# Slot times at which the next batch's activations are quantised within the attention pipeline

A Trainium2 kernel in Tile, reviewed for correctness before it was run.

## The reference

~~~python
import numpy as np
import jax
import jax.numpy as jnp
def _softmax(x, axis=-1):
    return jax.nn.softmax(x, axis=axis)
def _gelu(x):
    return jax.nn.gelu(x, approximate=True)
def _silu(x):
    return jax.nn.silu(x)
def _sigmoid(x):
    return jax.nn.sigmoid(x)
def _layernorm(x, axis=-1, eps=1e-05):
    m = jnp.mean(x, axis=axis, keepdims=True)
    v = jnp.var(x, axis=axis, keepdims=True)
    return (x - m) / jnp.sqrt(v + eps)
def _scatter_add(tgt, idx, src, axis=0):
    return tgt.at[idx].add(src)
def _segment_sum(src, seg, n):
    return jax.ops.segment_sum(src, seg, n)
kernel_name = 'mk_decoder_postln_d1_seqx_r4_c090d8'
def setup_inputs(seed: int=0):
    np.random.seed(seed)
    _w = jnp.asarray
    def _rec_inputs():
        import jax
        import jax.numpy as jnp
        _rk = jax.random.key(seed)
        x = -4.161e-06 + 1 * jax.random.normal(jax.random.fold_in(_rk, 1), (4, 512, 512), jnp.float32)
        _lenS = 512 - jax.random.randint(jax.random.fold_in(_rk, 7), (4,), 0, max(1, 512 // 4) + 1, jnp.int32)
        _lenS2 = 64 - jax.random.randint(jax.random.fold_in(_rk, 8), (4,), 0, max(1, 64 // 4) + 1, jnp.int32)
        _ctx_2048P = jax.random.normal(jax.random.fold_in(_rk, 11), (4, 16, 512), jnp.float32)
        _ctx_2048c = jax.random.dirichlet(jax.random.fold_in(_rk, 511), 0.3 * jnp.ones((16,), jnp.float32), (4, 64))
        _ctx_2048t = jnp.einsum('bsk,bkd->bsd', _ctx_2048c, _ctx_2048P)
        _ctx_2048t = _ctx_2048t * jax.lax.rsqrt(jnp.mean(jnp.square(_ctx_2048t)) + 1e-12) * 0.953939
        ctx_2048 = -0.000192764 + 0.999654 * (_ctx_2048t + 0.3 * jax.random.normal(jax.random.fold_in(_rk, 611), (4, 64, 512), jnp.float32))
        return (x, ctx_2048)
    x, ctx_2048 = _rec_inputs()
    def _L0_attn_setup():
        import jax, jax.numpy as jnp
        import numpy as np
        EMBED_DIM = 512
        NUM_HEADS = 32
        HEAD_DIM = EMBED_DIM // NUM_HEADS
        BATCH = 2
        SEQ_LEN = 512
        key = jax.random.key(seed)
        ks = jax.random.split(key, 5)
        scale = 1.0 / np.sqrt(EMBED_DIM)
        x = jax.random.normal(ks[0], (BATCH, SEQ_LEN, EMBED_DIM), dtype=jnp.float32)
        Wq = jax.random.normal(ks[1], (EMBED_DIM, EMBED_DIM), dtype=jnp.float32) * scale
        Wk = jax.random.normal(ks[2], (EMBED_DIM, EMBED_DIM), dtype=jnp.float32) * scale
        Wv = jax.random.normal(ks[3], (EMBED_DIM, EMBED_DIM), dtype=jnp.float32) * scale
        Wo = jax.random.normal(ks[4], (EMBED_DIM, EMBED_DIM), dtype=jnp.float32) * scale
        return {'x': x, 'Wq': Wq, 'Wk': Wk, 'Wv': Wv, 'Wo': Wo}
    _L0_attn_all = _L0_attn_setup()
    _L0_attn_in = {k: v for k, v in _L0_attn_all.items() if k in ('Wq', 'Wk', 'Wv', 'Wo')}
    del _L0_attn_all
    def _L0_xattn_setup():
        import jax, jax.numpy as jnp
        import numpy as np
        FP8_MAX = 448.0
        EPS = 1e-05
        def _fp8_roundtrip(x):
            return x.astype(jnp.float8_e4m3fn).astype(jnp.float32)
        def _div_clamp_fp8(x, scale):
            y = jnp.clip(x.astype(jnp.float32) / scale, -FP8_MAX, FP8_MAX)
            y = y.astype(jnp.bfloat16).astype(jnp.float32)
            return _fp8_roundtrip(y)
        def _ln(x, w, b):
            mu = jnp.mean(x, axis=-1, keepdims=True)
            var = jnp.mean(jnp.square(x - mu), axis=-1, keepdims=True)
            return (x - mu) * jax.lax.rsqrt(var + EPS) * w + b
        def _fp8_linear_pertensor(x, wq, w_scale, in_scale):
            xq = _div_clamp_fp8(x, in_scale)
            return jnp.einsum('bsi,oi->bso', xq * in_scale, wq) * w_scale
        def _gqa(q, k, v):
            scale = 1.0 / np.sqrt(q.shape[-1])
            scores = jnp.einsum('bsghd,btgd->bghst', q, k) * scale
            p = jax.nn.softmax(scores, axis=-1)
            return jnp.einsum('bghst,btgd->bsghd', p, v)
        key = jax.random.key(seed)
        ks = jax.random.split(key, 8)
        B, S, SC, H, NH, G, D = (2, 512, 128, 512, 16, 8, 128)
        def qw(k, out_f, in_f):
            w = jax.random.normal(k, (out_f, in_f), jnp.float32) * 0.02
            sc = jnp.max(jnp.abs(w)) / FP8_MAX
            return (_fp8_roundtrip(w / sc), sc.astype(jnp.float32))
        wq, wq_s = qw(ks[0], NH * D, H)
        wqx, wqx_s = qw(ks[1], NH * D, H)
        wk, wk_s = qw(ks[2], G * D, H)
        wv, wv_s = qw(ks[3], G * D, H)
        wproj, wp_s = qw(ks[4], H, 2 * NH * D)
        return {'hidden_states': jax.random.normal(ks[5], (B, S, H), jnp.float32), 'cond': jax.random.normal(ks[6], (B, SC, H), jnp.float32), 'ln_w': jnp.ones((H,), jnp.float32), 'ln_b': jnp.zeros((H,), jnp.float32), 'wq': wq, 'wq_scale': wq_s, 'q_in_scale': jnp.full((H,), 0.05, jnp.float32), 'wqx': wqx, 'wqx_scale': wqx_s, 'qx_in_scale': jnp.full((H,), 0.05, jnp.float32), 'wk': wk, 'wk_scale': wk_s, 'k_in_scale': jnp.full((H,), 0.05, jnp.float32), 'wv': wv, 'wv_scale': wv_s, 'v_in_scale': jnp.full((H,), 0.05, jnp.float32), 'w_kv_x': jax.random.normal(ks[7], (2 * G * D, H), jnp.float32) * 0.02, 'qln_w': jnp.ones((D,), jnp.float32), 'qln_b': jnp.zeros((D,), jnp.float32), 'kln_w': jnp.ones((D,), jnp.float32), 'kln_b': jnp.zeros((D,), jnp.float32), 'qxln_w': jnp.ones((D,), jnp.float32), 'qxln_b': jnp.zeros((D,), jnp.float32), 'kxln_w': jnp.ones((D,), jnp.float32), 'kxln_b': jnp.zeros((D,), jnp.float32), 'wproj': wproj, 'proj_w_scale': wp_s, 'proj_in_scale': jnp.asarray(0.05, jnp.float32), 'proj_smooth': jnp.full((2 * NH * D,), 0.05, jnp.float32)}
    _L0_xattn_all = _L0_xattn_setup()
    _L0_xattn_in = {k: v for k, v in _L0_xattn_all.items() if k in ('ln_w', 'ln_b', 'wq', 'wq_scale', 'q_in_scale', 'wqx', 'wqx_scale', 'qx_in_scale', 'wk', 'wk_scale', 'k_in_scale', 'wv', 'wv_scale', 'v_in_scale', 'w_kv_x', 'qln_w', 'qln_b', 'kln_w', 'kln_b', 'qxln_w', 'qxln_b', 'kxln_w', 'kxln_b', 'wproj', 'proj_w_scale', 'proj_in_scale', 'proj_smooth')}
    del _L0_xattn_all
    def _L0_ffn_setup():
        import jax, jax.numpy as jnp
        import numpy as np
        EPS = 1e-05
        def _quant_weight(w):
            scale = jnp.clip(jnp.mean(jnp.abs(w)), EPS, None)
            wq = jnp.clip(jnp.round(w / scale), -1.0, 1.0) * scale
            return w + jax.lax.stop_gradient(wq - w)
        def _quant_act(x):
            scale = 127.0 / jnp.clip(jnp.max(jnp.abs(x), axis=-1, keepdims=True), EPS, None)
            xq = jnp.clip(jnp.round(x * scale), -128.0, 127.0) / scale
            return x + jax.lax.stop_gradient(xq - x)
        def bitlinear(x, w):
            return jnp.einsum('btc,oc->bto', _quant_act(x), _quant_weight(w))
        key = jax.random.key(seed)
        k1, k2, k3 = jax.random.split(key, 3)
        B, T, C, F = (2, 1024, 512, 2048)
        x = jax.random.normal(k1, (B, T, C), dtype=jnp.float32)
        w_gate_up = jax.random.normal(k2, (2 * F, C), dtype=jnp.float32) * 0.02
        w_down = jax.random.normal(k3, (C, F), dtype=jnp.float32) * 0.02
        return {'x': x, 'w_gate_up': w_gate_up, 'w_down': w_down}
    _L0_ffn_all = _L0_ffn_setup()
    _L0_ffn_in = {k: v for k, v in _L0_ffn_all.items() if k in ('w_gate_up', 'w_down')}
    del _L0_ffn_all
    return {'x': x, 'ctx_2048': ctx_2048, 'L0_attn_Wq': _L0_attn_in['Wq'], 'L0_attn_Wk': _L0_attn_in['Wk'], 'L0_attn_Wv': _L0_attn_in['Wv'], 'L0_attn_Wo': _L0_attn_in['Wo'], 'L0_xattn_ln_w': _L0_xattn_in['ln_w'], 'L0_xattn_ln_b': _L0_xattn_in['ln_b'], 'L0_xattn_wq': _L0_xattn_in['wq'], 'L0_xattn_wq_scale': _L0_xattn_in['wq_scale'], 'L0_xattn_q_in_scale': _L0_xattn_in['q_in_scale'], 'L0_xattn_wqx': _L0_xattn_in['wqx'], 'L0_xattn_wqx_scale': _L0_xattn_in['wqx_scale'], 'L0_xattn_qx_in_scale': _L0_xattn_in['qx_in_scale'], 'L0_xattn_wk': _L0_xattn_in['wk'], 'L0_xattn_wk_scale': _L0_xattn_in['wk_scale'], 'L0_xattn_k_in_scale': _L0_xattn_in['k_in_scale'], 'L0_xattn_wv': _L0_xattn_in['wv'], 'L0_xattn_wv_scale': _L0_xattn_in['wv_scale'], 'L0_xattn_v_in_scale': _L0_xattn_in['v_in_scale'], 'L0_xattn_w_kv_x': _L0_xattn_in['w_kv_x'], 'L0_xattn_qln_w': _L0_xattn_in['qln_w'], 'L0_xattn_qln_b': _L0_xattn_in['qln_b'], 'L0_xattn_kln_w': _L0_xattn_in['kln_w'], 'L0_xattn_kln_b': _L0_xattn_in['kln_b'], 'L0_xattn_qxln_w': _L0_xattn_in['qxln_w'], 'L0_xattn_qxln_b': _L0_xattn_in['qxln_b'], 'L0_xattn_kxln_w': _L0_xattn_in['kxln_w'], 'L0_xattn_kxln_b': _L0_xattn_in['kxln_b'], 'L0_xattn_wproj': _L0_xattn_in['wproj'], 'L0_xattn_proj_w_scale': _L0_xattn_in['proj_w_scale'], 'L0_xattn_proj_in_scale': _L0_xattn_in['proj_in_scale'], 'L0_xattn_proj_smooth': _L0_xattn_in['proj_smooth'], 'L0_ffn_w_gate_up': _L0_ffn_in['w_gate_up'], 'L0_ffn_w_down': _L0_ffn_in['w_down']}
def reference(x, ctx_2048, L0_attn_Wq, L0_attn_Wk, L0_attn_Wv, L0_attn_Wo, L0_xattn_ln_w, L0_xattn_ln_b, L0_xattn_wq, L0_xattn_wq_scale, L0_xattn_q_in_scale, L0_xattn_wqx, L0_xattn_wqx_scale, L0_xattn_qx_in_scale, L0_xattn_wk, L0_xattn_wk_scale, L0_xattn_k_in_scale, L0_xattn_wv, L0_xattn_wv_scale, L0_xattn_v_in_scale, L0_xattn_w_kv_x, L0_xattn_qln_w, L0_xattn_qln_b, L0_xattn_kln_w, L0_xattn_kln_b, L0_xattn_qxln_w, L0_xattn_qxln_b, L0_xattn_kxln_w, L0_xattn_kxln_b, L0_xattn_wproj, L0_xattn_proj_w_scale, L0_xattn_proj_in_scale, L0_xattn_proj_smooth, L0_ffn_w_gate_up, L0_ffn_w_down):
    import jax
    import jax.numpy as jnp
    def _L0_attn_ref(x, Wq, Wk, Wv, Wo):
        import jax, jax.numpy as jnp
        import numpy as np
        EMBED_DIM = 512
        NUM_HEADS = 32
        HEAD_DIM = EMBED_DIM // NUM_HEADS
        BATCH = 2
        SEQ_LEN = 512
        q = jnp.einsum('bse,ef->bsf', x, Wq)
        k = jnp.einsum('bse,ef->bsf', x, Wk)
        v = jnp.einsum('bse,ef->bsf', x, Wv)
        qT = jnp.swapaxes(q, 1, 2)
        kT = jnp.swapaxes(k, 1, 2)
        vT = jnp.swapaxes(v, 1, 2)
        attn_scores = jnp.einsum('bes,bfs->bef', qT, kT) / np.sqrt(HEAD_DIM)
        attn_weights = jax.nn.softmax(attn_scores, axis=-1)
        attn_output = jnp.einsum('bef,bfs->bes', attn_weights, vT)
        attn_output = jnp.swapaxes(attn_output, 1, 2)
        return jnp.einsum('bse,ef->bsf', attn_output, Wo)
    def _L0_xattn_ref(hidden_states, cond, ln_w, ln_b, wq, wq_scale, q_in_scale, wqx, wqx_scale, qx_in_scale, wk, wk_scale, k_in_scale, wv, wv_scale, v_in_scale, w_kv_x, qln_w, qln_b, kln_w, kln_b, qxln_w, qxln_b, kxln_w, kxln_b, wproj, proj_w_scale, proj_in_scale, proj_smooth):
        import jax, jax.numpy as jnp
        import numpy as np
        FP8_MAX = 448.0
        EPS = 1e-05
        def _fp8_roundtrip(x):
            return x.astype(jnp.float8_e4m3fn).astype(jnp.float32)
        def _div_clamp_fp8(x, scale):
            y = jnp.clip(x.astype(jnp.float32) / scale, -FP8_MAX, FP8_MAX)
            y = y.astype(jnp.bfloat16).astype(jnp.float32)
            return _fp8_roundtrip(y)
        def _ln(x, w, b):
            mu = jnp.mean(x, axis=-1, keepdims=True)
            var = jnp.mean(jnp.square(x - mu), axis=-1, keepdims=True)
            return (x - mu) * jax.lax.rsqrt(var + EPS) * w + b
        def _fp8_linear_pertensor(x, wq, w_scale, in_scale):
            xq = _div_clamp_fp8(x, in_scale)
            return jnp.einsum('bsi,oi->bso', xq * in_scale, wq) * w_scale
        def _gqa(q, k, v):
            scale = 1.0 / np.sqrt(q.shape[-1])
            scores = jnp.einsum('bsghd,btgd->bghst', q, k) * scale
            p = jax.nn.softmax(scores, axis=-1)
            return jnp.einsum('bghst,btgd->bsghd', p, v)
        b, s, _ = hidden_states.shape
        sc = cond.shape[1]
        d = qln_w.shape[0]
        nh = wq.shape[0] // d
        g = wk.shape[0] // d
        hpg = nh // g
        ln_out = _ln(hidden_states, ln_w, ln_b)
        q = _fp8_linear_pertensor(ln_out, wq, wq_scale, q_in_scale).reshape(b, s, g, hpg, d)
        q = _ln(q, qln_w, qln_b)
        k = _fp8_linear_pertensor(ln_out, wk, wk_scale, k_in_scale).reshape(b, s, g, d)
        k = _ln(k, kln_w, kln_b)
        v = _fp8_linear_pertensor(ln_out, wv, wv_scale, v_in_scale).reshape(b, s, g, d)
        core = _gqa(q, k, v).reshape(b, s, nh * d)
        qx = _fp8_linear_pertensor(ln_out, wqx, wqx_scale, qx_in_scale).reshape(b, s, g, hpg, d)
        qx = _ln(qx, qxln_w, qxln_b)
        kvx = jnp.einsum('bsi,oi->bso', cond, w_kv_x)
        kx, vx = jnp.split(kvx, 2, axis=-1)
        kx = _ln(kx.reshape(b, sc, g, d), kxln_w, kxln_b)
        vx = vx.reshape(b, sc, g, d)
        xout = _gqa(qx, kx, vx).reshape(b, s, nh * d)
        cat = jnp.concatenate([core, xout], axis=-1)
        catq = _div_clamp_fp8(cat, proj_smooth)
        return jnp.einsum('bsi,oi->bso', catq, wproj) * (proj_in_scale * proj_w_scale)
    def _L0_ffn_ref(x, w_gate_up, w_down):
        import jax, jax.numpy as jnp
        import numpy as np
        EPS = 1e-05
        def _quant_weight(w):
            scale = jnp.clip(jnp.mean(jnp.abs(w)), EPS, None)
            wq = jnp.clip(jnp.round(w / scale), -1.0, 1.0) * scale
            return w + jax.lax.stop_gradient(wq - w)
        def _quant_act(x):
            scale = 127.0 / jnp.clip(jnp.max(jnp.abs(x), axis=-1, keepdims=True), EPS, None)
            xq = jnp.clip(jnp.round(x * scale), -128.0, 127.0) / scale
            return x + jax.lax.stop_gradient(xq - x)
        def bitlinear(x, w):
            return jnp.einsum('btc,oc->bto', _quant_act(x), _quant_weight(w))
        h = bitlinear(x, w_gate_up)
        a, b = jnp.split(h, 2, axis=-1)
        h = jax.nn.silu(a) * b
        return bitlinear(h, w_down)
    x = _layernorm(x + _L0_attn_ref(x, L0_attn_Wq, L0_attn_Wk, L0_attn_Wv, L0_attn_Wo), axis=-1)
    x = _layernorm(x + _L0_xattn_ref(x, ctx_2048, L0_xattn_ln_w, L0_xattn_ln_b, L0_xattn_wq, L0_xattn_wq_scale, L0_xattn_q_in_scale, L0_xattn_wqx, L0_xattn_wqx_scale, L0_xattn_qx_in_scale, L0_xattn_wk, L0_xattn_wk_scale, L0_xattn_k_in_scale, L0_xattn_wv, L0_xattn_wv_scale, L0_xattn_v_in_scale, L0_xattn_w_kv_x, L0_xattn_qln_w, L0_xattn_qln_b, L0_xattn_kln_w, L0_xattn_kln_b, L0_xattn_qxln_w, L0_xattn_qxln_b, L0_xattn_kxln_w, L0_xattn_kxln_b, L0_xattn_wproj, L0_xattn_proj_w_scale, L0_xattn_proj_in_scale, L0_xattn_proj_smooth), axis=-1)
    x = _layernorm(x + _L0_ffn_ref(x, L0_ffn_w_gate_up, L0_ffn_w_down), axis=-1)
    return x
_drawn_inputs = setup_inputs
def setup_inputs(seed=0):
    import zlib
    import numpy as np
    out = dict(_drawn_inputs(seed))
    spreads = {'L0_xattn_ln_w': (1.0, 0.588),
     'L0_xattn_ln_b': (0.0, 0.1),
     'L0_xattn_q_in_scale': (0.05000000074505806, 0.6),
     'L0_xattn_qx_in_scale': (0.05000000074505806, 0.6),
     'L0_xattn_k_in_scale': (0.05000000074505806, 0.6),
     'L0_xattn_v_in_scale': (0.05000000074505806, 0.6),
     'L0_xattn_qln_w': (1.0, 0.6),
     'L0_xattn_qln_b': (0.0, 0.8),
     'L0_xattn_kln_w': (1.0, 0.6),
     'L0_xattn_kln_b': (0.0, 0.8),
     'L0_xattn_qxln_w': (1.0, 0.6),
     'L0_xattn_qxln_b': (0.0, 0.621),
     'L0_xattn_kxln_w': (1.0, 0.6),
     'L0_xattn_kxln_b': (0.0, 0.8),
     'L0_xattn_proj_smooth': (0.05000000074505806, 0.2)}
    factors = {}
    for name, (base, spread) in spreads.items():
        noise = np.random.default_rng([zlib.crc32(name.encode()), seed]).standard_normal(out[name].shape)
        drawn = base * np.exp(spread * noise) if base else spread * noise
        out[name] = jnp.asarray(drawn.astype(out[name].dtype))
    for name, factor in factors.items():
        out[name] = (out[name] * factor).astype(out[name].dtype)
    return out
~~~

## The kernel before

This version read memory that it had not written, or went out of bounds:

~~~text
RuntimeError: Attempt to read data for sbuf tensor qa_5021 (id: 952) accessed memory that's potentially conflicting with
  - qa_1420 (line 153, id: 250)
~~~

Parts that the change does not touch are left out, as marked.

~~~python
import math
from contextlib import ExitStack
import concourse.bass as bass
import concourse.tile as tile
from concourse import mybir
from concourse._compat import with_exitstack
from concourse.masks import make_identity
F32 = mybir.dt.float32
BF16 = mybir.dt.bfloat16
I32 = mybir.dt.int32
U16 = mybir.dt.uint16
F32R = mybir.dt.float32r
AF = mybir.ActivationFunctionType
ALU = mybir.AluOpType
AX = mybir.AxisListType
PSUM = bass.MemoryType.PSUM
P = 128
B, S, C = 4, 512, 512
SC = 64
NT = B * S // P
TPB = S // P
KC = C // P
G, HPG, D = 8, 2, 128
NH = G * HPG
F = 2048
FC = F // P
EPS = 1e-5
RND = 1.5 * 2.0**23
LN_W, LN_B = 0, 4
IN_SCALE = 8
SMOOTH = 24
QLN_W, QLN_B, QXLN_W, QXLN_B, KLN_W, KLN_B, KXLN_W, KXLN_B = range(56, 64)
NPAR = 64
WQ_S, WQX_S, WK_S, WV_S, PW_S, PIN_S = range(6)
# ... lines 35 to 53 left out
):
    nc = tc.nc
    sm_scale = 1.0 / math.sqrt(D)
    GP = G // 2
    nc.scalar.preload_act_table_set("natural_log_exp_and_others")
    def pool_in(stack, name, bufs, **kw):
        return stack.enter_context(tc.tile_pool(name=name, bufs=bufs, **kw))
    L, R = dict(side="left", reuse_waits="tile"), dict(side="right", reuse_waits="tile")
# ... lines 62 to 65 left out
    ident = const.tile([P, P], F32, name="ident")
    make_identity(nc, ident)
    nhalf = const.tile([P, 8], F32, name="nhalf")
    nc.vector.memset(nhalf, -0.5)
    x1d = [keep.tile([P, C], F32, name=f"x1d{t}", tag=f"x1d{t}") for t in range(NT)]
    x2d = [keep.tile([P, C], F32, name=f"x2d{t}", tag=f"x2d{t}") for t in range(NT)]
    def load_x(b, src, queue=nc.gpsimd):
        xb = [xres.tile([P, C], F32, name="x", tag="x") for _ in range(TPB)]
# ... lines 74 to 76 left out
    def rstd_of(var, scale=1.0):
        n = var.shape[1]
        y = small.tile([P, n], F32, name="rstd", tag=f"rstd{n}")
# ... lines 80 to 82 left out
    def layernorm(tiles, dsts):
        n = len(tiles)
        st = small.tile([P, n, 6], F32, name="ln_st", tag=f"ln_st{n}")
        mv = small.tile([P, n, 2], F32, name="ln_mv", tag=f"ln_mv{n}")
# ... lines 87 to 97 left out
    par_t = const.tile([P, NPAR], F32, name="par_t")
    scal_t = const.tile([P, 6], F32, name="scal_t")
    inv_t = const.tile([P, SMOOTH + 2 * NH - IN_SCALE], F32, name="inv_t")
    psc_t = const.tile([P, 1], F32, name="psc_t")
    lsc_t = const.tile([P, 16], F32, name="lsc_t")
    qp_t = const.tile([P, 4], F32, name="qp_t")
    mag_t = const.tile([P, 48], F32, name="mag_t")
    tsc_t = const.tile([P, 2], F32, name="tsc_t")
    tinv_t = const.tile([P, 2], F32, name="tinv_t")
    rest_t = const.tile([P, 4 * G], F32, name="rest_t")
    flag_t = const.tile([P, 1], I32, name="flag_t")
    nrnd = const.tile([P, 1], F32, name="nrnd")
    nc.vector.memset(nrnd, -RND)
    ones = const.tile([P, P], F32, name="ones")
    nc.vector.memset(ones, 1.0)
    ident_h = const.tile([P, P], BF16, name="ident_h")
# ... lines 114 to 125 left out
    def fp8_quant(dst, parts, n):
        y = fqp.tile([P, n * S], BF16, name="fq_y", bufs=4)
        m = fqp.tile([P, n * S], BF16, name="fq_m")
# ... lines 129 to 135 left out
    def quantise_steps(xb, ps_pool, tag):
        qa, xh, lns = {}, [], []
        def normalise():
            xh.extend(hat.tile([P, C], F32, name="xh", tag="hat") for _ in range(TPB))
            layernorm(xb, xh)
        def turn(c):
            pt = ps_pool.tile([P, 4, P], F32, name="pt", tag=tag)
            for i in range(TPB):
                nc.tensor.transpose(pt[:, i, :], xh[i][:, c * P : (c + 1) * P], ident)
            ln = lnp.tile([P, S], F32, name="lnT")
# ... lines 146 to 150 left out
        def quantise(w, c0):
            if c0 == 0:
                qa[w] = quants.tile([P, KC, S], F32R, name="qa", tag="qa")
# ... lines 154 to 161 left out
    wl_d = {
        (gp, w, c): keep.tile([P, 2, C], F32, name="wl_d", tag=f"wl{gp}_{w}_{c}")
        for gp in range(GP) for w in range(3) for c in range(KC)
    }
    wb_d = [keep.tile([P, 8, C], BF16, name="wb_d", tag=f"wb{gp}") for gp in range(GP)]
    kx_d = {(pr, g): keep.tile([P, P], F32, name="kx_d", tag=f"kx{pr}_{g}") for pr in range(2) for g in range(G)}
    vx_d = {(pr, g): keep.tile([P, D], F32, name="vx_d", tag=f"vx{pr}_{g}") for pr in range(2) for g in range(G)}
# ... lines 169 to 175 left out
    w_q, w_k, w_vT, w_o = (wA.tile([P, KC, C], F32, name=n, tag=n) for n in ("wq1", "wk1", "wvT", "wo1"))
# ... lines 177 to 189 left out
    def act(name):
        return actA.tile([P, 4, C], F32, name=name, tag="act")
    def product(lhs, rhs, done, n=C):
        ps = psA.tile([P, C], F32, name="psA_", tag="psA")
# ... lines 194 to 196 left out
    class Feature:
# ... lines 198 to 208 left out
        def mirror(self, r):
            if r:
                pt = psAt.tile([P, 4, P], F32, name="ptA", tag="ptA")
# ... lines 212 to 216 left out
        def turn(self, i):
            if i == 0:
                self.xT = act("xT")
            pt = psAt.tile([P, 4, P], F32, name="ptA", tag="ptA")
# ... lines 221 to 231 left out
        def scores(self):
            self.a = act("a1")
            def softmax(e, ps):
                nm = small.tile([P, 1], F32, name="nm")
                rs = small.tile([P, 1], F32, name="rsum")
# ... lines 237 to 266 left out
    def prepare_linear(gp, w, c):
        gs = slice(2 * gp, 2 * gp + 2)
        r = prep.tile([P, 4, D], F32, name="wr", bufs=6)
# ... lines 270 to 278 left out
        mean = small.tile([P, m], F32, name="w_mean", tag=f"w_mean{m}")
# ... lines 280 to 284 left out
        d = prep.tile([P, 2, C], F32R, name="wd")
# ... lines 286 to 291 left out
    def prepare_proj(g, j):
        r = prep.tile([P, C], F32, name="wr", bufs=6)
        nc.sync.dma_start(r, wproj[g, :, j, :])
        yield
        d = prep.tile([P, C], BF16, name="wb")
# ... lines 297 to 301 left out
    def load_context(g):
        wkv.append(prep.tile([P, KC, 2 * D], F32, name="wkv"))
        nc.gpsimd.dma_start(wkv[-1], wkvx[g])
    def prepare_context(g):
# ... lines 306 to 308 left out
        for pr in range(2):
            ps = psA.tile([P, C], F32, name="psA_", tag="psA")
# ... lines 311 to 315 left out
            st = small.tile([P, 6], F32, name="kx_st")
            mv = small.tile([P, 2], F32, name="kx_mv")
# ... lines 318 to 320 left out
            kv = prep.tile([P, 2, D], F32, name="kv", bufs=4)
# ... lines 322 to 325 left out
    def turn_context():
        pt = psAt.tile([P, 4, P], F32, name="ptA", tag="ptA")
        for j, (pr, g, kv) in enumerate(turned):
            nc.tensor.transpose(pt[:, j, :], kv[:, 0, :], ident)
        kT = prep.tile([P, 4, P], F32, name="kxT", bufs=1)
# ... lines 331 to 338 left out
    def ternary_mean(w, n, j, i, at):
        r = prep.tile([P, C], F32, name="wr", bufs=6)
# ... lines 341 to 385 left out
    for pr in range(2):
        t = prep.tile([P, KC, 2, SC], F32, name="cT", tag=f"cT{pr}", bufs=1)
# ... lines 388 to 391 left out
    def turn_wv(c):
        pt = psAt.tile([P, 4, P], F32, name="ptA", tag="ptA")
# ... lines 394 to 434 left out
    for j, (lo, hi, count) in enumerate(((0, 32, 2 * F * C), (32, 48, F * C))):
        tot = small.tile([P, 1], F32, name="t_tot")
        nc.vector.tensor_reduce(tot, mag_t[:, lo:hi], AX.X, ALU.add)
        pm = psA.tile([P, C], F32, name="psA_", tag="psA")
# ... lines 439 to 441 left out
    tot = small.tile([P, 1], F32, name="t_tot")
    nc.vector.tensor_reduce(tot, rest_t, AX.X, ALU.add)
    pm = psA.tile([P, C], F32, name="psA_", tag="psA")
# ... lines 445 to 488 left out
    def statistics():
        while fresh:
            unit, w, i, ps = fresh.pop(0)
            n = 2 if w == 2 else 4
            stt = small.tile([P, n, 3], F32, name="qk_st", tag=f"qk_st{n}")
# ... lines 494 to 499 left out
    def scale():
        while unscaled:
            unit, w, n, ps, y = unscaled.pop(0)
            xn = (hat if n == 4 else hatk).tile([P, n, D], F32, name="xn", tag="hat")
# ... lines 504 to 518 left out
    def round_later(y, dst, due):
        n = y.shape[1]
        m = fqp.tile([P, n], BF16, name="fq_m")
# ... lines 522 to 529 left out
    class Unit:
# ... lines 531 to 537 left out
        def load_linear(self, w):
            ws = [wts.tile([P, 2, C], F32R, name="wl", tag="wl") for _ in range(KC)]
# ... lines 540 to 542 left out
        def linear(self, w, i):
# ... lines 544 to 549 left out
            ps = ps_mm.tile([P, C], F32, name="pl", tag="mm")
# ... lines 551 to 559 left out
            if w == 2:
                def copy():
                    self.val.append(vals.tile([P, 2 * D], F32, name="val"))
                    nc.scalar.copy(self.val[i], ps[:, 2 * D :])
                early.append(copy)
        def turn(self, w, j):
# ... lines 566 to 570 left out
            pt = ps_t.tile([P, 4, P], F32, name="pt", tag="pt")
            for i in range(TPB):
                nc.tensor.transpose(pt[:, i, :], self.xn[w][i][:, j, :], ident)
            def copy():
                t = qkp.tile([P, S], F32, name=name, tag=name, bufs=n)
# ... lines 576 to 580 left out
        def score(self, h, i):
            self.ps = ps_s.tile([P, S], F32, name="ps", tag="pt")
# ... lines 583 to 586 left out
            self.nm = small.tile([P, 1], F32, name="nm")
            nc.vector.tensor_reduce(self.nm, self.ps, AX.X, ALU.max, negate=True)
        def exponents(self):
            self.p = prob.tile([P, S], F32, name="p", tag="p")
            self.rs = small.tile([P, 1], F32, name="rsum")
# ... lines 592 to 595 left out
        def turn_score(self, i, p):
            if i == 0:
                self.pT = probT.tile([P, TPB, S], F32, name="pT")
            pt = ps_t.tile([P, 4, P], F32, name="pt", tag="pt")
            transpose4(pt, p, ident)
            nc.scalar.copy(self.pT[:, :, i * P : (i + 1) * P], pt)
        def value(self, h):
            po = ps_mm.tile([P, S], F32, name="po", tag="mm")
# ... lines 604 to 610 left out
        def finish(self, half, j, h, po):
            if h == 0:
                self.half[half] = fqp.tile([P, 2 * S], BF16, name="fq_y", bufs=4)
# ... lines 614 to 616 left out
            if h == 1:
                q = catq.tile([P, 2, S], BF16 if parts == 1 else F32R, name="cq")
                round_later(y, q.rearrange("p h s -> p (h s)"), 1)
                self.cq[j, half] = q
        def load_context(self, j):
            g = 2 * self.gp + j
            pr, bh = self.b // 2, (self.b % 2) * SC
            self.kx[j] = cross.tile([P, SC], F32, name="kxT")
            nc.sync.dma_start(self.kx[j], kx_d[pr, g][:, bh : bh + SC])
            self.vx[j] = cross.tile([P, D], F32, name="vx")
            for h in range(HPG):
                nc.sync.dma_start(self.vx[j][h * SC : (h + 1) * SC, :], vx_d[pr, g][bh : bh + SC, :])
        def context_scores(self, j):
            ps = ps_s.tile([P, TPB, HPG, SC], F32, name="psx", tag="pt")
            for i in range(TPB):
                for h in range(HPG):
                    nc.tensor.matmul(
                        ps[:, i, h, :], lhsT=self.qxT[2 * j + h][:, i * P : (i + 1) * P],
                        rhs=self.kx[j], start=True, stop=True,
                    )
            mx = small.tile([P, TPB * HPG], F32, name="mx")
            rs = small.tile([P, TPB * HPG], F32, name="rsx")
            ps3 = ps.rearrange("p i h t -> p (i h) t")
            wide = lambda t: t.unsqueeze(2).broadcast_to([P, TPB * HPG, SC])
            def exponents():
                p3 = self.p3 = prob.tile([P, TPB * HPG, SC], F32, name="p3", tag="p3", bufs=1)
                nc.vector.tensor_tensor(p3, ps3, wide(mx), ALU.subtract)
                nc.scalar.activation(p3, p3, AF.Exp)
            def quotients():
                nc.vector.reciprocal(rs, rs)
                nc.gpsimd.tensor_tensor(self.p3, self.p3, wide(rs), ALU.mult)
            later.add(1, 1, 0.7, lambda: nc.vector.tensor_reduce(mx, ps3, AX.X, ALU.max))
            later.add(1, 1, 0.7, exponents)
            later.add(2, 2, 0.7, lambda: nc.vector.tensor_reduce(rs, self.p3, AX.X, ALU.add))
            later.add(2, 2, 0.2, quotients)
        def context_turn(self):
            pt = ps_t.tile([P, 4, P], F32, name="pt", tag="pt")
            transpose4(pt, self.p3.rearrange("p a t -> p (a t)"), ident)
            def copy():
                self.pxT = cross.tile([P, S], F32, name="pxT", bufs=1)
                nc.scalar.copy(self.pxT, pt.rearrange("p i s -> p (i s)"))
            early.append(copy)
        def context_values(self, j):
            for h in range(HPG):
                po = ps_mm.tile([P, S], F32, name="po", tag="mm")
                hs = slice(h * SC, (h + 1) * SC)
                nc.tensor.matmul(po, lhsT=self.vx[j][hs, :], rhs=self.pxT[hs, :], start=True, stop=True)
                early.append(lambda h=h, po=po: self.finish(1, j, h, po))
        def load_out(self, pairs=()):
            if parts == 1:
                wb = wpp.tile([P, 8, C], BF16, name="wb", tag="wp")
                nc.sync.dma_start(wb, wb_d[self.gp])
                self.wp = [(wb[:, k, :],) for k in range(8)]
                return
            self.wp = [None] * 8
            for k in (4 * j + 2 * half + h for j, half in pairs for h in range(HPG)):
                r = wpp.tile([P, C], F32, name="wr", tag="wr", bufs=1)
                nc.sync.dma_start(r, wproj[2 * self.gp + k // 4, :, k % 4, :])
                w = wpp.tile([P, 2, C], F32R, name="wp", tag="wp")
                nc.scalar.copy(w[:, 0, :], r)
                nc.vector.tensor_tensor(w[:, 1, :], r, w[:, 0, :].bitcast(F32), ALU.subtract)
                self.wp[k] = w[:, 0, :], w[:, 1, :]
        def out(self, i, pairs, first=True, last=True):
            if first:
                self.pp[i] = ps_mm.tile([P, C], F32, name="pp", tag="mm")
            pp = self.pp[i]
            terms = [
                (self.cq[j, half][:, h, i * P : (i + 1) * P], w)
                for j, half in pairs for h in range(HPG) for w in self.wp[4 * j + 2 * half + h]
            ]
            for n, (q, w) in enumerate(terms):
                nc.tensor.matmul(
                    pp, lhsT=q, rhs=w, start=(first and n == 0), stop=(last and n == len(terms) - 1)
                )
            if not last:
                return
            done = self.gp == GP - 1 and pairs[-1] == (1, 0)
            xb = xbs[self.b]
            if i == 0 and done:
                self.ln = [small.tile([P, TPB, k], F32, name=f"x_ln{k}", tag=f"x_ln{k}") for k in (6, 2)]
            def add():
                nc.vector.scalar_tensor_tensor(xb[i], pp, psc_t, xb[i], ALU.mult, ALU.add)
                if done:
                    later.add(0, 2, 0.9, lambda: ln_statistics(xb[i], i, *self.ln))
                if done and i == TPB - 1:
                    later.add(0, 2, 0.0, lambda: ln_apply(self.ln[1], xb, xb, store))
            def store(t):
                nc.sync.dma_start(x2d[self.b * TPB + t], xb[t])
            later.add(1, 1, 0.8, add)
    def ln_statistics(t, i, st6, mv):
        nc.vector.bn_stats(st6[:, i, :], t)
        nc.vector.bn_aggr(mv[:, i, :], st6[:, i, :])
    def ln_apply(mv, src, dst, then):
        y = rstd_of(mv[:, :, 1])
        def apply(t):
            nc.vector.tensor_scalar(
                dst[t], src[t], mv[:, t, 0:1], y[:, t : t + 1], ALU.subtract, ALU.mult
            )
            then(t)
        for t in range(TPB):
            later.add(1, 3, 0.6, lambda t=t: apply(t))
    PAIRS = (0, 0), (0, 1), (1, 1), (1, 0)
    class Inputs:
        def __init__(self, b):
            xb = xbs[b] = load_x(b, lambda t: x1d[t], nc.sync)
            self.qa = qas[b] = {}
            self.lns = [None] * KC
            self.xh = xh = [hat.tile([P, C], F32, name="xh", tag="hat") for _ in range(TPB)]
            ln = [small.tile([P, TPB, k], F32, name=f"x_ln{k}", tag=f"x_ln{k}") for k in (6, 2)]
            for i in range(TPB):
                later.add(1, 2, 0.9, lambda i=i: ln_statistics(xb[i], i, *ln))
            later.add(1, 2, 0.0, lambda: ln_apply(ln[1], xb, xh, lambda t: None))
        def turn(self, c):
            pt = ps_t.tile([P, 4, P], F32, name="pt", tag="pt")
            for i in range(TPB):
                nc.tensor.transpose(pt[:, i, :], self.xh[i][:, c * P : (c + 1) * P], ident)
            def copy():
                ln = self.lns[c] = lnp.tile([P, S], F32, name="lnT")
                nc.scalar.activation(
                    ln, pt.rearrange("p i s -> p (i s)"), AF.Identity,
                    scale=par_t[:, LN_W + c : LN_W + c + 1], bias=par_t[:, LN_B + c : LN_B + c + 1],
                )
            early.append(copy)
        def quantise(self, w, c0):
            def begin():
                if c0 == 0:
                    self.qa[w] = quants.tile([P, KC, S], F32R, name="qa", tag="qa")
                y = fqp.tile([P, 2 * S], BF16, name="fq_y", bufs=4)
                for j in range(2):
                    col = 4 * w + c0 + j
                    nc.scalar.activation(
                        y[:, j * S : (j + 1) * S], self.lns[c0 + j], AF.Copy,
                        scale=inv_t[:, col : col + 1],
                    )
                round_later(y, self.qa[w][:, c0 : c0 + 2, :].rearrange("p c s -> p (c s)"), 1)
            early.append(begin)
    gu, dn = [], []
    ternary = [(wgu, j, 0) for j in range(8)] + [(wdn, j, 1) for j in range(4)]
    tern_d = [keep.tile([P, 4 * C], BF16, name="tern_d", tag=f"tern{k}") for k in range(12)]
    def prepare_ternary(k, part):
        src, j, mean = ternary[k]
        cols = slice(part * C, (part + 1) * C)
        r = raws.tile([P, C], F32, name="raw")
        nc.sync.dma_start(r, src[j][:, cols])
        def last():
            nc.vector.tensor_scalar(r, r, -1.0, RND, ALU.max, ALU.add)
            early.append(finish)
        def finish():
            t = raws.tile([P, C], BF16, name="tern")
            nc.scalar.activation(t, r, AF.Identity, bias=nrnd)
            nc.sync.dma_start(tern_d[k][:, cols], t)
        later.add(1, 2, 0.3, lambda: nc.vector.tensor_scalar(
            r, r, tinv_t[:, mean : mean + 1], 1.0, ALU.mult, ALU.min))
        later.add(2, 3, 0.3, last)
    NU = B * GP
    xbs = {0: load_x(0, lambda t: x1d[t])}
    qas = {0: qa}
    units = {0: Unit(0)}
    inputs_of = {}
    in_slots = ExitStack()
    in_slots.enter_context(tc.manual_schedule(engines={
        mybir.EngineType.DVE, mybir.EngineType.Activation, mybir.EngineType.Pool}))
    def warm(*pieces):
        run_early()
        scale()
        for f, *a in pieces:
            f(*a)
        statistics()
        later.run(1)
        later.slot += 1
    me = units[0]
    for i in range(TPB):
        warm((me.linear, 2, i))
    for i in range(TPB):
        warm((me.linear, 0, i))
    for i, (w, j) in enumerate(((2, 0), (2, 1), (0, 0), (0, 1))):
        warm((me.linear, 1, i), (me.turn, w, j))
    warm((me.turn, 0, 2))
    def plan(u):
        me, last, nxt = units[u], units.get(u - 1), units.get(u + 1)
        pl = {s: [] for s in range(16)}
        def add(s, f, *a):
            pl[s].append(lambda: f(*a))
        if nxt:
            for s, w, i in LINEARS:
                add(s, nxt.linear, w, i)
        add(0, me.turn, 0, 3)
        for j in range(4):
            add(1 + j, me.turn, 1, j)
        if nxt:
            for s, w, j in TURNS:
                add(s, nxt.turn, w, j)
        for j, (l, a, t, v) in enumerate(CONTEXT):
            add(l, me.load_context, j)
            add(a, me.context_scores, j)
            add(t, me.context_turn)
            add(v, me.context_values, j)
        if last:
            add(1, last.load_out)
            last.pp = {}
            for i, s in enumerate(OUT):
                add(s, last.out, i, PAIRS)
        if me.gp != GP - 2 and len(prepared) < 12:
            for part in range(4):
                add(4 * part, prepare_ternary, len(prepared), part)
            prepared.append(u)
        b = me.b + 1
        if me.gp == GP - 2 and b < B:
            add(0, lambda: inputs_of.update({b: Inputs(b)}))
            for c in range(KC):
                add(5 + c, lambda c=c: inputs_of[b].turn(c))
            quants_at = ((7, 2, 0), (9, 2, 2), (11, 3, 0), (13, 3, 2), (15, 0, 0))
        elif me.gp == GP - 1 and b < B:
            quants_at = ((1, 0, 2), (4, 1, 0), (8, 1, 2))
        else:
            quants_at = ()
        for s, w, c in quants_at:
            add(s, lambda w=w, c=c: inputs_of[b].quantise(w, c))
        return pl
    prepared = []
    LINEARS = (
        (0, 2, 0), (1, 2, 1), (3, 2, 2), (5, 2, 3), (7, 0, 0), (8, 0, 1), (9, 0, 2), (11, 0, 3),
        (12, 1, 0), (13, 1, 1), (13, 1, 2), (15, 1, 3),
    )
    TURNS = (9, 2, 0), (10, 2, 1), (13, 0, 0), (14, 0, 1), (15, 0, 2)
    CONTEXT = (1, 4, 8, 9), (6, 8, 12, 13)
    OUT = 5, 7, 9, 11
    scored = []
    heads = []
    for u in range(NU):
        if u + 1 < NU:
            units[u + 1] = Unit(u + 1)
        me = units[u]
        pl = plan(u)
        for s in range(16):
            h, i = divmod(s, TPB)
            run_early()
            me.score(h, i)
            scale()
            if i == 2 and heads:
                me.exponents()
                m, k = heads.pop(0)
                m.value(k)
            if len(scored) == 2:
                m, *k = scored.pop(0)
                m.turn_score(*k)
            if i != 2 or u + h == 0:
                me.exponents()
            scored.append((me, i, me.p))
            if i == TPB - 1:
                heads.append((me, h))
            for f in pl[s]:
                f()
            later.run(0.9)
            me.quotients()
            statistics()
            later.run(0.9)
            later.slot += 1
            if u == NU - 1 and s == 0:
                right.close()
                right = ctx.enter_context(ExitStack())
                wf = pool_in(ctx, "wf", 1, **R)
                for k in range(12):
                    t = wf.tile([P, 4 * C], BF16, name=f"tern_{k}", tag=f"tern_{k}")
                    nc.sync.dma_start(t, tern_d[k])
                    (gu if k < 8 else dn).append(t)
    me = units[NU - 1]
    me.pp = {}
    me.load_out()
    run_early()
    for m, *k in scored:
        m.turn_score(*k)
    later.run(9)
    me.value(3)
    for i in range(3):
        me.out(i, PAIRS[:3], True, False)
    later.slot += 1
    for _ in range(3):
        run_early()
        later.run(9)
        later.slot += 1
    for i in range(TPB):
        if i == 3:
            me.out(i, PAIRS)
        else:
            me.out(i, PAIRS[3:], False, True)
    flush()
    in_slots.close()
    right.close()
    st.close()
    inputs.close()
    def feed_forward():
        with ExitStack() as st:
            pool = lambda name, bufs, **kw: st.enter_context(tc.tile_pool(name=name, bufs=bufs, **kw))
            act = pool("act", 3, reuse_waits="tile")
            ps_h = pool("ps_h", 4, space=PSUM)
            ps_f = pool("ps_f", 3, space=PSUM)
            ps_d = pool("ps_d", 1, space=PSUM)
            def int8_rows(src, n, name, w_scale):
                sc = small.tile([P, 1], F32, name=f"{name}_sc")
                inv = small.tile([P, 1], F32, name=f"{name}_inv")
                ds = small.tile([P, 1], F32, name=f"{name}_ds")
                nc.vector.tensor_reduce(sc, src, AX.X, ALU.max, apply_absolute_value=True)
                nc.vector.tensor_scalar(sc, sc, EPS, 1.0 / 127.0, ALU.max, ALU.mult)
                nc.vector.reciprocal(inv, sc)
                nc.vector.tensor_tensor(ds, sc, w_scale, ALU.mult)
                xi = act.tile([P, n], BF16, name=f"{name}_i")
                r = src if n > C else act.tile([P, n], F32, name=f"{name}_r")
                for c in range(0, n, 2 * C):
                    cs = slice(c, min(c + 2 * C, n))
                    nc.gpsimd.tensor_scalar(r[:, cs], src[:, cs], inv, RND, ALU.mult, ALU.add)
                    nc.gpsimd.tensor_scalar(xi[:, cs], r[:, cs], 1.0, -RND, ALU.mult, ALU.add)
                return xi, ds
            class Token:
                def __init__(self, t):
                    self.t = t
                    self.x = xres.tile([P, C], F32, name="x", tag="x")
                    nc.sync.dma_start(self.x, x2d[t])
                    self.xi, self.ds = int8_rows(self.x, C, "xi", tsc_t[:, 0:1])
                def turn_in(self):
                    pt = ps_f.tile([P, 4, P], BF16, name="ptf")
                    transpose4(pt, self.xi, ident_h)
                    self.xiT = act.tile([P, KC, P], BF16, name="xiT")
                    nc.scalar.copy(self.xiT, pt)
                    self.h = act.tile([P, F], F32, name="h")
                def up(self, j):
                    pg = ps_h.tile([P, C], F32, name="pg", tag="ph")
                    pu = ps_h.tile([P, C], F32, name="pu", tag="ph")
                    for ps, w in ((pg, gu[2 * j]), (pu, gu[2 * j + 1])):
                        for c in range(KC):
                            nc.tensor.matmul(
                                ps, lhsT=self.xiT[:, c, :], rhs=w[:, c * C : (c + 1) * C],
                                start=(c == 0), stop=(c == KC - 1),
                            )
                    hj = self.h[:, j * C : (j + 1) * C]
                    nc.scalar.activation(hj, pg, AF.Silu, scale=self.ds)
                    nc.vector.scalar_tensor_tensor(hj, pu, self.ds, hj, ALU.mult, ALU.mult)
                    if j == 3:
                        self.hi, self.ds2 = int8_rows(self.h, F, "hi", tsc_t[:, 1:2])
                        self.hiT = []
                def turn_mid(self, j):
                    pt = ps_f.tile([P, 4, P], BF16, name="ptf")
                    transpose4(pt, self.hi[:, j * C : (j + 1) * C], ident_h)
                    ht = act.tile([P, 4, P], BF16, name="hiT", bufs=8)
                    nc.scalar.copy(ht, pt)
                    self.hiT.append(ht)
                def down(self):
                    pd = ps_d.tile([P, C], F32, name="pd", tag="pd")
                    for f in range(FC):
                        nc.tensor.matmul(
                            pd, lhsT=self.hiT[f // 4][:, f % 4, :],
                            rhs=dn[f // 4][:, (f % 4) * C : (f % 4 + 1) * C],
                            start=(f == 0), stop=(f == FC - 1),
                        )
                    nc.vector.scalar_tensor_tensor(self.x, pd, self.ds2, self.x, ALU.mult, ALU.add)
                    layernorm([self.x], [self.x])
                    nc.sync.dma_start(out[self.t * P : (self.t + 1) * P, :], self.x)
            toks = [Token(t) for t in range(3)]
            toks[0].turn_in()
            for t in range(NT + 2):
                me = toks[t] if t < NT else None
                back = toks[t - 2] if t >= 2 else None
                for j in range(4):
                    if me:
                        me.up(j)
                    if j == 1 and t + 1 < NT:
                        toks[t + 1].turn_in()
                    if back:
                        back.turn_mid(j)
                if t + 3 < NT:
                    toks.append(Token(t + 3))
                if back:
                    back.down()
    feed_forward()
    in_order.close()
    rest = nc.values_load(flag_t[0:1, 0:1], min_val=0, max_val=1)
    with tc.If(rest > 0):
        st = ExitStack()
        parts = 2
        turned_as = {0: ("qT", 4), 1: ("qxT", 4), 2: ("kT", 2)}
        open_inputs(st, st, 4)
        open_attention(st, st, 4, 4, 2, 1, 2, 2, False)
        for b in range(B):
            new = Inputs(b)
            flush()
            for c in range(KC):
                new.turn(c)
                flush()
            for w in range(4):
                for c in (0, 2):
                    new.quantise(w, c)
                    flush()
            for gp in range(GP):
                me = Unit(b * GP + gp)
                me.pp = {}
                for w in (2, 0, 1):
                    for i in range(TPB):
                        me.linear(w, i)
                        flush()
                    for j in range(2 if w == 2 else 4):
                        me.turn(w, j)
                        flush()
                for j in range(2):
                    for h in (2 * j, 2 * j + 1):
                        for i in range(TPB):
                            me.score(h, i)
                            me.exponents()
                            me.quotients()
                            me.turn_score(i, me.p)
                        me.value(h)
                        flush()
                    me.load_context(j)
# ... lines 1029 to 1088 left out
def kernel(**inputs):
# ... lines 1090 to 1093 left out
    args = [
        nc.dram_tensor(name, v.shape, mybir.dt.from_np(v.dtype), kind="ExternalInput").ap()
        for name, v in arrays.items()
    ]
    args.append(nc.dram_tensor("out_0_dram", (B * S, C), F32, kind="ExternalOutput").ap())
# ... lines 1099 to 1103 left out
~~~

## The change

The attention part runs in sixteen slots per unit, and while one batch's third head group is processed, the next batch's normalised input is transposed and quantised into the `qa` tiles. The change starts those five quantisation pieces one slot sooner, at slots 6, 8, 10, 12 and 14. The deferred rounding of the key and value inputs is then in the instruction stream before the next unit's first linear, issued at slot 0 of the following unit, reads them. The pieces that follow in the last head group keep their slots.

~~~diff
--- before.py
+++ after.py
@@ -824,9 +824,9 @@
         if me.gp == GP - 2 and b < B:
             add(0, lambda: inputs_of.update({b: Inputs(b)}))
             for c in range(KC):
                 add(5 + c, lambda c=c: inputs_of[b].turn(c))
-            quants_at = ((7, 2, 0), (9, 2, 2), (11, 3, 0), (13, 3, 2), (15, 0, 0))
+            quants_at = ((6, 2, 0), (8, 2, 2), (10, 3, 0), (12, 3, 2), (14, 0, 0))
         elif me.gp == GP - 1 and b < B:
             quants_at = ((1, 0, 2), (4, 1, 0), (8, 1, 2))
         else:
             quants_at = ()
~~~

## The check

The check is the build for the chip, then a run in the instruction-level simulator with its race detector on. The run must end, and the outputs must be finite and agree with the reference within bounds. The ways it can end:

A. it passes
B. a data race: two accesses to the same memory (SBUF, PSUM or DRAM) that nothing orders, a PSUM bank conflict among them
C. a semaphore race: a wait that different increments can meet, or an increment or clear that is not ordered with a wait and can change what the wait sees
D. deadlock or hang: instructions wait on each other for ever, whether the build finds the cycle, the simulator stops, or the run times out
E. NaN or inf turns up in an output or on the way
F. wrong values: finite, but they differ from the reference by more than the check allows
G. a read of memory that was never written or still holds another tile's data, or an access out of bounds
H. the build refuses the kernel: no space, an operand or instruction that the hardware rules do not allow, or a check of the builder such as low-precision accumulation
I. the chip stops the program with an error

## The review, before the run

**What the old error says.** `qa_5021` had a slot, yet some bytes read through it still belonged to first-batch tile `qa_1420`. That fits a half-written tile. `quantise` fills a `qa` tile in two halves (`c0` 0 and 2), and a linear reads all four chunks.

The tightest reader is `(0, 2, 0)` in `LINEARS`. At slot 0 of the `GP - 1` unit, the next batch's first unit reads `qa[2]` and, judging by the value columns, `qa[3]`.

**Old timing of `qa[3]`, second half.** It is planned at 13, so `begin` runs from `run_early()` in slot 14 and `round_later(..., 1)` queues the rounding there. Context `j=1` has its values at 13, so its `finish` also rounds from slot 14 and is queued first. Two roundings then share the `later.run(0.9)` calls of slots 14 and 15. A spill lands in slot 16, where `f()` for the linear comes before `later.run`.

**New timing.** Planned at 12, `begin` runs in 13 and queues the rounding there. The context rounding queues one slot later, behind this one, and slot 15 remains as slack. With a rounding cost near 2.8, carrying the queue forward from slot 8 leaves about 1.6 entering slot 14. The rounding then ends in slot 14. A deadline of `due + 1` would force it by 15 anyway.

**Inputs of the earlier `begin`.** Piece `(6, 2, 0)` runs in slot 7 and needs `lns[0]` and `lns[1]`. `turn(1)` sits in slot 6 and its `copy` also runs in slot 7. In `plan`, the `turn` calls are added before the `quants_at` loop, so `copy` precedes `begin` if `early` is first-in first-out. `(8, 2, 2)` with `turn(3)` is the same case. Both operations are on ScalarE in manual order. Safe unless `run_early` reverses its list.

**Reuse of `qa` slots.** The old `qa[2]` and `qa[3]` are last read by `linear(2, 3)` at slot 5, `qa[0]` at 11 and `qa[1]` at 15. New first writes fall at about slot 8 (`qa[2]`), 12 (`qa[3]`), 16 (`qa[0]`) and next-unit slot 6 (`qa[1]`). Four slots suffice, and each write follows its release in program order.

**`fq_y`, `bufs=4`.** Open tiles, counting each rounding as unfinished until two slots after it is queued:
- Slot 9: three.
- Slot 11: the head half, `qa[2]` second half, context 0 and `qa[3]` first half make four.
- Slot 13: three.
- Slot 15: `qa[3]` second half, context 1, a new head half and `qa[0]` make four.

The limit is reached, never passed. The old order also peaked at four.

**`fq_m`.** The new order pairs `qa[3]` first half with the head rounding of slot 11. The old order already had such pairs at 10 and 14.

**Other `qa` deadlines.** `qa[0]` second half is begun at slot 2 and read at 7. `qa[1]` second half is begun at 9 and read at 12. It has the same number of rounding slots as the moved `qa[3]`, but more rivals: context sums 0.9, an output add 0.8 and ternary pieces at slot 10.

**Unchanged and checked:** PSUM tags and bank use, `xh` (written before `turn` at slots 5 to 8), `lnT` lifetimes, matmul start flags, shapes and dtypes. The arithmetic is identical, so numerics do not move. Semaphores are all generated by the framework.

**Least trust:** the hidden bodies of `round_later` and the `later` queue, above all for `qa[1]` second half at `(8, 1, 2)`. A last step allowed as late as `due + 2` could miss slot 12 there and repeat the old error. The old run probably stopped before reaching that read. Batch boundaries 2 and 3 and the tail were likewise not reached by the old run.

Chances: A 0.63, B 0.03, C 0.01, D 0.06, E 0.02, F 0.04, G 0.17, H 0.03, I 0.01.

Forecast: A.

## The result

The version produced NaN or inf.

~~~text
NonfiniteError: tern_d_2598 has 262144 nan elements, 100%
~~~

## The repair

A later version passed the same check. Against the failing version:

~~~diff
--- before.py
+++ after.py
@@ -810,19 +810,19 @@
             add(l, me.load_context, j)
             add(a, me.context_scores, j)
             add(t, me.context_turn)
             add(v, me.context_values, j)
         if last:
             add(1, last.load_out)
             last.pp = {}
             for i, s in enumerate(OUT):
                 add(s, last.out, i, PAIRS)
-        if me.gp != GP - 2 and len(prepared) < 12:
+        if not (me.gp == GP - 2 and me.b + 1 < B) and len(prepared) < 12:
             for part in range(4):
                 add(4 * part, prepare_ternary, len(prepared), part)
             prepared.append(u)
         b = me.b + 1
         if me.gp == GP - 2 and b < B:
             add(0, lambda: inputs_of.update({b: Inputs(b)}))
             for c in range(KC):
                 add(5 + c, lambda c=c: inputs_of[b].turn(c))
             quants_at = ((6, 2, 0), (8, 2, 2), (10, 3, 0), (12, 3, 2), (14, 0, 0))
~~~

## Why

**The fault.** The last ternary weight tile is read back before any part of it has been stored. The planning condition is:

`if me.gp != GP - 2 and len(prepared) < 12:`

The reader is the loop under `if u == NU - 1 and s == 0:`, which issues `nc.sync.dma_start(t, tern_d[k])` for all twelve `k`.

**The count.** `B` is 4 and `GP` is 4, so `NU` is 16. The condition admits head groups 0, 1 and 3 of every batch, three units per batch:
- batch 0: units 0, 1, 3 take `k` 0, 1, 2
- batch 1: units 4, 5, 7 take 3, 4, 5
- batch 2: units 8, 9, 11 take 6, 7, 8
- batch 3: units 12, 13, 15 take 9, 10, 11

All twelve tiles are planned, but `k = 11` falls in unit 15, which is `NU - 1`. Its four parts are planned at slots 0, 4, 8 and 12 of that unit, by `add(4 * part, prepare_ternary, len(prepared), part)`. The reload is issued at the end of slot 0 of the same unit.

Even part 0 comes too late. Its store sits in `finish`, which `last` only puts on a list with `early.append(finish)`. The main loop calls `run_early()` at the top of a slot, so no such store comes before slot 1. All four stores of `tern_d[11]` therefore follow its reload in code order. The framework orders accesses as they are traced, so the load has no earlier write to wait for.

**The message.** A `tern_d` tile is `[P, 4 * C]`, or 128 × 2048 = 262144 elements. The tool reports 262144 NaN elements, 100%. That is one whole tile with nothing yet written to it, as the count predicts for `k = 11`. `k = 10` is planned in unit 13, a whole unit before the reload.

**The diff under review.** Moving `quants_at` by one slot did not cause this. The condition and the reload are the same in both versions, and the earlier one stopped at the `qa` read. With that error gone, the run reached a fault that was already there.

**The repair.** The new condition is:

`if not (me.gp == GP - 2 and me.b + 1 < B) and len(prepared) < 12:`

Skipping head group `GP - 2` leaves room for the next batch's `Inputs`, `turn` and `quantise`, which are planned only when `b < B`. In the last batch there is no next batch, so unit 14 was skipped for nothing. Unit 14 now takes `k = 11`, and at unit 15 `len(prepared)` is already 12. Its last part is planned at slot 12 of unit 14, and the reload is issued at the end of slot 0 of unit 15, four slots later.

This cures the fault: the stores now precede the load in code order, and the load gets a real dependency. The repair changes only this line. The moved `quants_at` values stand unaltered in the version that passed.

**Not settled.** The body of `later` is left out, so the spare time between the last store of `k = 11` and the reload cannot be counted exactly. The passing run shows that it is enough. The number in `tern_d_2598` is not tied to a `k` by anything printed; the match rests on the count.

## On a chip

By the code, yes: `tern_d[11]` would be loaded with whatever bytes its memory held, and that tile becomes the last entry of `dn`, which `down` uses for every token, so every output row could be wrong without an error. No chip run is shown; this rests on the order of the DMAs in the code.

## The review in hindsight

The review worked out the `qa` timing well, and the passing version keeps those slot times, so its conclusion about `quants_at` held.

What was missing is a step after the last sentence of its least-trust paragraph: "Batch boundaries 2 and 3 and the tail were likewise not reached by the old run." That sentence was right, but the review noted that the tail was unproven and then did not trace it. `tern_d` appears nowhere among the buffers checked; ternary pieces are mentioned only as rivals for queue time. The list headed "Unchanged and checked" names PSUM tags, `xh`, `lnT` and start flags, and leaves out this buffer.

Three printed lines were enough: `me.gp != GP - 2 and len(prepared) < 12`, the slots `4 * part`, and `if u == NU - 1 and s == 0:`. Three units per batch over four batches give exactly twelve, so the twelfth tile is produced in the very unit whose slot 0 reads all twelve. The hidden bodies are little obstacle: `Unit(b * GP + gp)` shows how units are numbered, `run_early()` is by its name what runs the `early` list, and the loop next calls it in slot 1. E was given 0.02.

## What to carry to other kernels

When a change removes an early stop, the code behind that stop has not been tested; trace it to the end as if it were new. For work spread over loop trips under a condition, count which trip makes the last item and compare it with the trip and slot that consume the whole set. A total that comes out right does not show that the last item is on time. Here a read traced before its write got no wait from the framework and returned memory that had not yet been written.
